# Ordering of the residual-row loads on the ScalarE queue, and of the routing-index step after the stores of the conditioned rows

A Trainium2 kernel in raw Bass, reviewed for correctness before it was run.

## The reference

~~~python
import numpy as np
import jax
import jax.numpy as jnp
def _softmax(x, axis=-1):
    return jax.nn.softmax(x, axis=axis)
def _gelu(x):
    return jax.nn.gelu(x, approximate=True)
def _silu(x):
    return jax.nn.silu(x)
def _sigmoid(x):
    return jax.nn.sigmoid(x)
def _layernorm(x, axis=-1, eps=1e-05):
    m = jnp.mean(x, axis=axis, keepdims=True)
    v = jnp.var(x, axis=axis, keepdims=True)
    return (x - m) / jnp.sqrt(v + eps)
def _scatter_add(tgt, idx, src, axis=0):
    return tgt.at[idx].add(src)
def _segment_sum(src, seg, n):
    return jax.ops.segment_sum(src, seg, n)
kernel_name = 'mk_adaln_ffn_d1_seqx_r4_92a0b3'
def setup_inputs(seed: int=0):
    np.random.seed(seed)
    _w = jnp.asarray
    def _rec_inputs():
        import jax
        import jax.numpy as jnp
        _rk = jax.random.key(seed)
        x = -7.109e-05 + 0.9999 * jax.random.normal(jax.random.fold_in(_rk, 1), (2, 1024, 256), jnp.float32)
        _lenS = 1024 - jax.random.randint(jax.random.fold_in(_rk, 7), (2,), 0, max(1, 1024 // 4) + 1, jnp.int32)
        _lenS2 = 1024 - jax.random.randint(jax.random.fold_in(_rk, 8), (2,), 0, max(1, 1024 // 4) + 1, jnp.int32)
        cond_512 = 0.0061147 + 1.02565 * jax.random.normal(jax.random.fold_in(_rk, 11), (2, 128), jnp.float32)
        return (x, cond_512)
    x, cond_512 = _rec_inputs()
    def _L0_cond_setup():
        import jax, jax.numpy as jnp
        import numpy as np
        W_DIM = 128
        CLAMP = 256.0
        key = jax.random.key(seed)
        ks = jax.random.split(key, 6)
        B, L, C = (8, 2048, 256)
        return {'x': jax.random.normal(ks[0], (B, L, C), dtype=jnp.float32), 'w': jax.random.normal(ks[1], (B, W_DIM), dtype=jnp.float32), 'weight': jax.random.normal(ks[2], (C, C), dtype=jnp.float32), 'bias': jax.random.normal(ks[3], (C,), dtype=jnp.float32), 'affine_w': jax.random.normal(ks[4], (C, W_DIM), dtype=jnp.float32), 'affine_b': jnp.ones((C,), dtype=jnp.float32)}
    _L0_cond_all = _L0_cond_setup()
    _L0_cond_in = {k: v for k, v in _L0_cond_all.items() if k in ('weight', 'bias', 'affine_w', 'affine_b')}
    del _L0_cond_all
    def _L0_ffn_setup():
        import jax, jax.numpy as jnp
        import numpy as np
        E = 8
        K = 2
        D = 256
        F = 256
        B, S = (2, 512)
        key = jax.random.key(seed)
        ks = jax.random.split(key, 8)
        sc = 1.0 / np.sqrt(D)
        scf = 1.0 / np.sqrt(F)
        return {'x': jax.random.normal(ks[0], (B, S, D), dtype=jnp.float32), 'gate_w': jax.random.normal(ks[1], (D, E), dtype=jnp.float32) * sc, 'sw_gate': jax.random.normal(ks[2], (D, F), dtype=jnp.float32) * sc, 'sw_up': jax.random.normal(ks[3], (D, F), dtype=jnp.float32) * sc, 'sw_down': jax.random.normal(ks[4], (F, D), dtype=jnp.float32) * scf, 'ew_gate': jax.random.normal(ks[5], (E, D, F), dtype=jnp.float32) * sc, 'ew_up': jax.random.normal(ks[6], (E, D, F), dtype=jnp.float32) * sc, 'ew_down': jax.random.normal(ks[7], (E, F, D), dtype=jnp.float32) * scf}
    _L0_ffn_all = _L0_ffn_setup()
    _L0_ffn_in = {k: v for k, v in _L0_ffn_all.items() if k in ('gate_w', 'sw_gate', 'sw_up', 'sw_down', 'ew_gate', 'ew_up', 'ew_down')}
    del _L0_ffn_all
    return {'x': x, 'cond_512': cond_512, 'L0_cond_weight': _L0_cond_in['weight'], 'L0_cond_bias': _L0_cond_in['bias'], 'L0_cond_affine_w': _L0_cond_in['affine_w'], 'L0_cond_affine_b': _L0_cond_in['affine_b'], 'L0_ffn_gate_w': _L0_ffn_in['gate_w'], 'L0_ffn_sw_gate': _L0_ffn_in['sw_gate'], 'L0_ffn_sw_up': _L0_ffn_in['sw_up'], 'L0_ffn_sw_down': _L0_ffn_in['sw_down'], 'L0_ffn_ew_gate': _L0_ffn_in['ew_gate'], 'L0_ffn_ew_up': _L0_ffn_in['ew_up'], 'L0_ffn_ew_down': _L0_ffn_in['ew_down']}
def reference(x, cond_512, L0_cond_weight, L0_cond_bias, L0_cond_affine_w, L0_cond_affine_b, L0_ffn_gate_w, L0_ffn_sw_gate, L0_ffn_sw_up, L0_ffn_sw_down, L0_ffn_ew_gate, L0_ffn_ew_up, L0_ffn_ew_down):
    import jax
    import jax.numpy as jnp
    def _L0_cond_ref(x, w, weight, bias, affine_w, affine_b):
        import jax, jax.numpy as jnp
        import numpy as np
        W_DIM = 128
        CLAMP = 256.0
        B, L, C = x.shape
        gain = 1.0 / np.sqrt(W_DIM).astype(np.float32)
        styles = w @ (affine_w * gain).T + affine_b
        ws = weight[None, :, :] * styles[:, None, :]
        dcoefs = jax.lax.rsqrt(jnp.sum(ws * ws, axis=2) + 1e-08)
        xm = x * styles[:, None, :]
        y = jnp.einsum('blc,oc->blo', xm, weight)
        y = y * dcoefs[:, None, :]
        y = jnp.clip(y + bias, -CLAMP, CLAMP)
        return y
    def _L0_ffn_ref(x, gate_w, sw_gate, sw_up, sw_down, ew_gate, ew_up, ew_down):
        import jax, jax.numpy as jnp
        import numpy as np
        E = 8
        K = 2
        D = 256
        F = 256
        B, S = (2, 512)
        b, s, d = x.shape
        xf = x.reshape(-1, d)
        T = xf.shape[0]
        silu = jax.nn.silu
        shared = silu(xf @ sw_gate) * (xf @ sw_up) @ sw_down
        gate = jax.nn.softmax(xf @ gate_w, axis=-1)
        topw, topi = jax.lax.top_k(gate, K)
        topw = topw / (topw.sum(axis=-1, keepdims=True) + 1e-20)
        w = jnp.zeros((T, E), dtype=gate.dtype).at[jnp.arange(T)[:, None], topi].add(topw)
        h = jnp.einsum('td,edf->etf', xf, ew_gate)
        u = jnp.einsum('td,edf->etf', xf, ew_up)
        y = jnp.einsum('etf,efd->etd', silu(h) * u, ew_down)
        routed = jnp.einsum('etd,te->td', y, w)
        return (shared + routed).reshape(b, s, d)
    x = x + _L0_ffn_ref(_L0_cond_ref(x, cond_512, L0_cond_weight, L0_cond_bias, L0_cond_affine_w, L0_cond_affine_b), L0_ffn_gate_w, L0_ffn_sw_gate, L0_ffn_sw_up, L0_ffn_sw_down, L0_ffn_ew_gate, L0_ffn_ew_up, L0_ffn_ew_down)
    return x
_drawn_inputs = setup_inputs
def setup_inputs(seed=0):
    import zlib
    import numpy as np
    out = dict(_drawn_inputs(seed))
    spreads = {'L0_cond_affine_b': (1.0, 0.2)}
    factors = {}
    for name, (base, spread) in spreads.items():
        noise = np.random.default_rng([zlib.crc32(name.encode()), seed]).standard_normal(out[name].shape)
        drawn = base * np.exp(spread * noise) if base else spread * noise
        out[name] = jnp.asarray(drawn.astype(out[name].dtype))
    for name, factor in factors.items():
        out[name] = (out[name] * factor).astype(out[name].dtype)
    return out
~~~

## The kernel before

This version failed with a semaphore race:

~~~text
SemaphoreRace: Activation (I-689) increments semaphore 108:base_in0 from 16 to 32 and is not ordered after Pool (I-184)'s wait for it >= 16, which can be met by Activation (I-660) (incremented it to 16) and also by this update: on hardware the wait may pass after either.
~~~

Parts that the change does not touch are left out, as marked.

~~~python
from contextlib import ExitStack
import concourse.bass as bass
from concourse import mybir
P = 128
F32 = mybir.dt.float32
F32R = mybir.dt.float32r
BF16 = mybir.dt.bfloat16
I32 = mybir.dt.int32
U32 = mybir.dt.uint32
ALU = mybir.AluOpType
ACT = mybir.ActivationFunctionType
AX_X = mybir.AxisListType.X
CLAMP = 256.0
STYLE_DIM = 128
GAIN = float(STYLE_DIM) ** -0.5
DEMOD_EPS = 1e-8
TOPW_EPS = 1e-20
TOP = 2
OUT_OF_RANGE = float(1 << 20)
FAR_BELOW = -3e38
def adaln_moe_ffn(nc, xT, x_rows, small, ffn_w, out, batches, n_experts):
    T, C = x_rows.shape
    KC = C // P
    F = C
    FFN_W = 2 * F + C
    E = n_experts
    NF = E + 1
    TILES = T // P
    GT = 4
    GROUPS = TILES // GT
    PAIRS = TOP * TILES
    ROUTED = PAIRS + E - 1
    SLOTS = 48
    TURNS = ROUTED // 3
    MAPPED = ROUTED + 3
    FRONT = 9
    BEHIND = FRONT + ROUTED
    STEPS = TILES + ROUTED
    R = 3
    INVERT = 2
    INDICES = 3
    ZR = 6
    LOOP = (FRONT + R, BEHIND - R)
    assert FRONT % R == 0 and ROUTED % R == 0 and KC == 2 and GROUPS == 4 and SLOTS >= ROUTED
    at, col = 0, {}
    for name, n in (("affT", C), ("condT", batches), ("affb", KC), ("bias", KC), ("gate", KC * E), ("WT", KC * C)):
        col[name] = slice(at, at + n)
        at += n
    SMALL = at
    HEAD = col["WT"].start
    y_rows = nc.dram_tensor("y_rows", (T, C), F32).ap()
    z_rows = nc.dram_tensor("z_rows", (TOP * T, C), F32).ap()
    with ExitStack() as ctx:
        def sb(name, shape, dt=F32):
            return ctx.enter_context(nc.sbuf_tensor(name, shape, dt))
        def sem(name):
            return ctx.enter_context(nc.semaphore(name))
# ... lines 58 to 89 left out
        with ExitStack() as stage1:
            ws1 = lambda name, shape, dt=F32: stage1.enter_context(nc.sbuf_tensor(name, shape, dt))
# ... lines 92 to 119 left out
        bank = [ctx.enter_context(nc.psum_tensor(f"bank{i}", [P, 512], F32)) for i in range(8)]
# ... lines 121 to 129 left out
        BEFORE, SLOT_AT = 16, 16 + (TILES + 1) * E
# ... lines 131 to 152 left out
        rows_copied = sem("rows_copied")
        y_stored = sems("y_stored", 2)
        logit_mm = sem("logit_mm")
        w_hi_done = sem("w_hi_done")
# ... lines 157 to 181 left out
        z_out = sems("z_out", R)
        shared_added = sem("shared_added")
        z_back = sems("z_back", ZR)
        fin1 = sem("fin1")
# ... lines 186 to 189 left out
        WT = small_sb[:, col["WT"]].rearrange("p (k o) -> p k o", k=KC)
# ... lines 191 to 194 left out
        z_v = z_rows.rearrange("(a n p) c -> p n a c", p=P, a=TOP)
        batch_of = lambda g: g // (GROUPS // batches)
        def routed(n):
            return not isinstance(n, int) or FRONT <= n < BEHIND
# ... lines 199 to 218 left out
        def _(sp):
# ... lines 220 to 224 left out
            def store_y(g):
                sp.wait_ge(rows_copied, 2 * g + 2)
                sp.dma_start(y_v[:, g * GT:(g + 1) * GT, :], y_row[:, g % 2, :, :]).then_inc(y_stored[g % 2], 16)
            sp.dma_start(small_sb[:, 0:HEAD], small[:, 0:HEAD]).then_inc(head_in, 16)
            sp.dma_start(small_sb[:, HEAD:SMALL], small[:, HEAD:SMALL]).then_inc(W_in, 16)
            for g in range(GROUPS):
                load_x(g)
            for g in range(GROUPS):
                store_y(g)
            for slot in range(R):
# ... lines 235 to 244 left out
            for t in range(TILES):
                store(t)
                if t + ZR < TILES:
                    load_z(t + ZR)
            sp.wait_ge(stored, 16 * TILES)
        @block.gpsimd
        def _(pool):
            pool.memset(ones[:, :], 1.0)
            pool.memset(ident[:, :], 0.0).then_inc(consts, 1)
            pool.wait_ge(consts, 1)
            pool.affine_select(out=ident[:, :], in_=ident[:, :], compare_op=ALU.not_equal, fill=1.0,
                               base=0, pattern=[[-1, P]], channel_multiplier=1).then_inc(consts, 1)
            pool.wait_ge(W_in, 16)
            pool.tensor_tensor(W_sq[:, :, :], WT, WT, ALU.mult).then_inc(W_sq_done, 1)
            for e in range(E):
                pool.memset(rank[:, :, e:e + 1], float(E - e))
            pool.memset(ones_b[:, :], 1.0)
            pool.memset(member[:, TILES, :], 0.0)
            pool.memset(picked[:, 0, :], 0.0)
            pool.memset(escan[:, :, :], 0.0).then_inc(iotas, 1)
            pool.iota(iota_map[:, :], [[1, MAPPED]], base=0, channel_multiplier=0,
                      allow_small_or_imprecise_dtypes=True)
            pool.iota(iota_pair[:, :], [[1, PAIRS]], base=1, channel_multiplier=0,
                      allow_small_or_imprecise_dtypes=True)
            pool.iota(part[:, :], [[0, 1]], base=0, channel_multiplier=1,
                      allow_small_or_imprecise_dtypes=True)
            pool.wait_ge(iotas, 1)
            pool.affine_select(out=below[:, :], in_=ones_b[:, :], compare_op=ALU.is_gt, fill=0.0,
                               base=0, pattern=[[1, P]], channel_multiplier=-1).then_inc(iotas, 1)
            def split_w(f):
                pool.wait_ge(w_in[f % 2], 16 * (f // 2 + 1))
                pool.wait_ge(w_hi_done, f + 1)
                pool.tensor_tensor(w_lo[:, f, :, :], w_raw[:, f % 2, :, :], f32(w_hi[:, f, :, :]),
                                   ALU.subtract).then_inc(w_lo_even, 1)
            pool.iota(iota_row[:, :, :], [[1, P], [0, PAIRS]], base=0, channel_multiplier=0,
                      allow_small_or_imprecise_dtypes=True).then_inc(iotas, 1)
            split_w(0)
            pool.iota(iota_slot[:, :, :], [[1, SLOTS], [0, PAIRS]], base=0, channel_multiplier=0,
                      allow_small_or_imprecise_dtypes=True).then_inc(iotas, 1)
            split_w(2)
            split_w(4)
            def shared_lo(n):
                pool.wait_ge(xT_hi_done, n + 1)
                pool.tensor_tensor(xT_s[:, n % R, 1, :, :], base[:, shared_tile(n), :, :],
                                   f32(xT_s[:, n % R, 0, :, :]), ALU.subtract).then_inc(shared_lo_done, 1)
            def add_shared(n):
                t = shared_tile(n)
                pool.wait_ge(z_read, n + 1)
                pool.wait_ge(base_in[t % R], 16 * (t // R + 1))
                pool.tensor_tensor(base_rows[:, t, :], z_sb[:, n % R, :], base_rows[:, t, :],
                                   ALU.add).then_inc(shared_added, 1)
            def gather(n):
                r = slot_tile(n)
                if r >= R:
                    pool.wait_ge(t1_mm, r - R + 1)
                pool.indirect_dma_start(x_in_sb[:, n % R, :], None, y_rows,
                                        bass.IndirectOffsetOnAxis(ap=slot_g[:, r:r + 1], axis=0)
                                        ).then_inc(gathered[n % R], 16)
            def scatter(n):
                pool.wait_ge(z_read, n + 1)
                r = slot_tile(n)
                pool.indirect_dma_start(z_rows, bass.IndirectOffsetOnAxis(ap=slot_s[:, r:r + 1], axis=0),
                                        z_sb[:, n % R, :], None, bounds_check=TOP * T - 1,
                                        oob_is_err=False).then_inc(z_out[n % R], 16)
            for n in range(R):
                shared_lo(n)
            for n in range(STEPS):
                if is_step(n + 3) and not routed(n + 3):
                    shared_lo(n + 3)
                if n + 2 * R < BEHIND and n >= FRONT:
                    gather(n + 2 * R)
                if routed(n):
                    scatter(n)
                else:
                    add_shared(n)
                if n == 1:
                    split_w(6)
                if n == INDICES + 1:
                    pool.wait_ge(slots_done, 1)
                    for slot in range(2):
                        pool.wait_ge(y_stored[slot], 16 * (GROUPS // 2))
                    for m in range(FRONT, FRONT + R):
                        gather(m)
                    split_w(8)
                if FRONT - R <= n < FRONT:
                    gather(n + 2 * R)
                if n == FRONT - 1:
                    pool.wait_ge(slots_done, 2)
        @block.scalar
        def _(act):
            act.wait_ge(consts, 1)
            act.activation(warm[:, :], ones[:, :], ACT.Sqrt)
            def load_w(f):
                if f >= 2:
                    act.wait_ge(w_hi_done, f - 1)
                    wait_split(act, f - 2)
                act.dma_start(w_raw[:, f % 2, :, :], ffn_w[f]).then_inc(w_in[f % 2], 16)
            def split_w(f):
                act.wait_ge(w_in[f % 2], 16 * (f // 2 + 1))
                act.copy(w_hi[:, f, :, :], w_raw[:, f % 2, :, :]).then_inc(w_hi_done, 1)
                if 1 <= f < 7:
                    load_w(f + 1)
            def bias_y(g):
                for k in range(KC):
                    act.wait_ge(cond_mm, g * KC + k + 1)
                    act.activation(base[:, g * GT:(g + 1) * GT, k, :],
                                   y_ps[g % 2][k][:, :].rearrange("p (t m) -> p t m", t=GT), ACT.Identity,
                                   bias=biasT[:, k:k + 1],
                                   scale=demod[:, k, batch_of(g):batch_of(g) + 1]).then_inc(y_biased, 1)
            def copy_rows(g):
                if g >= 2:
                    act.wait_ge(y_stored[g % 2], 16 * (g // 2))
                for h in range(2):
                    act.wait_ge(rows_mm, 2 * g + h + 1)
                    act.copy(y_row[:, g % 2, 2 * h:2 * h + 2, :],
                             rows_ps[h][:, :].rearrange("p (t c) -> p t c", t=2)).then_inc(rows_copied, 1)
            for k in range(KC):
                act.wait_ge(xT_in[0][k], 16)
            load_w(0)
            load_w(1)
            act.wait_ge(demod_done, 1)
            act.activation(dem[:, 1, :, :], dem[:, 0, :, :], ACT.Sqrt).then_inc(demod_sqrt, 1)
            act.wait_ge(demod_done, 5)
            bias_y(0)
            split_w(0)
            bias_y(1)
            split_w(1)
            copy_rows(0)
            split_w(2)
            bias_y(2)
            split_w(3)
            copy_rows(1)
            split_w(4)
            bias_y(3)
            split_w(5)
            copy_rows(2)
            copy_rows(3)
            def xT_hi(n, slot):
                if routed(n):
                    act.wait_ge(t1_mm, slot_tile(n) + 1)
                    source = t1_ps
                else:
                    act.wait_ge(y_clipped, GROUPS)
                    source = base[:, shared_tile(n), :, :]
                if not isinstance(n, int) or n >= R:
                    act.wait_ge(gu_mm, n - R + 1)
                act.copy(xT_s[:, slot, 0, :, :], source).then_inc(xT_hi_done, 1)
            def silu(n, slot):
                act.wait_ge(gu_mm, n + 1)
                if not isinstance(n, int) or n >= R:
                    act.wait_ge(product_done, n - R + 1)
                act.activation(hidden[:, 0, slot, :], gu[slot][:, 0:F], ACT.Silu).then_inc(silu_done, 1)
            def load_base(n):
                t = shared_tile(n)
                act.wait_ge(shared_lo_done, t + 1)
                act.dma_start(base_rows[:, t, :], x_rows_v[:, t, :]).then_inc(base_in[t % R], 16)
            def aT_hi(n):
                act.wait_ge(t2_mm, n + 1)
                act.copy(aT[:, 0, :, :], t2_ps).then_inc(aT_hi_done, 1)
            def read_z(n, slot, turn):
                act.wait_ge(down_mm, n + 1)
                if not isinstance(n, int) or FRONT + R <= n < BEHIND + R:
                    act.wait_ge(z_out[slot], (turn - FRONT // R) * 16)
                elif n >= R:
                    act.wait_ge(shared_added, shared_tile(n - R) + 1)
                act.copy(z_sb[:, slot, :], z_ps).then_inc(z_read, 1)
            def iteration(n, slot, turn):
                aT_hi(n)
                if is_step(n + 3):
                    xT_hi(n + 3, slot)
                if is_step(n + 2):
                    silu(n + 2, (slot + 2) % R)
                    if not routed(n + 2):
                        load_base(n + 2)
                read_z(n, slot, turn)
                if isinstance(n, int) and n in (0, 2, 4):
                    split_w(6 + n // 2)
                if isinstance(n, int) and n == 3:
                    load_w(8)
                if isinstance(n, int) and n == FRONT - R - 1:
                    act.wait_ge(exp_ready, 2)
                    act.activation(prob[:, :, :], less[:, :, :], ACT.Exp).then_inc(exp_done, 1)
                    act.activation(e_pair[:, :, :], picked[:, :, :], ACT.Exp).then_inc(exp_done, 1)
            for n in range(R):
                xT_hi(n, n)
            silu(0, 0)
            silu(1, 1)
            load_base(0)
            load_base(1)
            walk(act, iteration)
        @block.vector
        def _(dve):
            count = [0]
            def link(ins):
                count[0] += 1
                ins.then_inc(rt, 1)
                dve.wait_ge(rt, count[0])
            def scale_x(g):
                for k in range(KC):
                    dve.wait_ge(xT_in[g % 2][k], 16 * (g // 2 + 1))
                    if g >= 2:
                        dve.wait_ge(cond_mm, (g - 1) * KC)
                    dve.tensor_scalar(x_mod[:, g % 2, k, :], x_raw[:, g % 2, k, :],
                                      styles[:, k, batch_of(g):batch_of(g) + 1], None,
                                      ALU.mult).then_inc(x_scaled, 1)
            def clip_y(g):
                dve.wait_ge(y_biased, (g + 1) * KC)
                dve.tensor_scalar(base[:, g * GT:(g + 1) * GT, :, :], base[:, g * GT:(g + 1) * GT, :, :],
                                  CLAMP, -CLAMP, ALU.min, ALU.max).then_inc(y_clipped, 1)
            def split_w(f):
                dve.wait_ge(w_in[f % 2], 16 * (f // 2 + 1))
                dve.wait_ge(w_hi_done, f + 1)
                dve.tensor_tensor(w_lo[:, f, :, :], w_raw[:, f % 2, :, :], f32(w_hi[:, f, :, :]),
                                  ALU.subtract).then_inc(w_lo_odd, 1)
            dve.wait_ge(head_in, 16)
            dve.wait_ge(style_mm, 1)
            for k in range(KC):
                ins = dve.tensor_scalar(styles[:, k, :], style_ps[:, k, :], GAIN, affb[:, k:k + 1],
                                        ALU.mult, ALU.add)
            link(ins)
            dve.tensor_tensor(styles_sq[:, :, :], styles[:, :, :], styles[:, :, :], ALU.mult).then_inc(styles_done, 1)
            scale_x(0)
            v, root, c = (dem[:, i, :, :] for i in range(3))
            dve.wait_ge(demod_mm, 1)
            dve.tensor_scalar(v, demod_ps, DEMOD_EPS, None, ALU.add).then_inc(demod_done, 1)
            dve.wait_ge(demod_sqrt, 1)
            dve.reciprocal(demod[:, :, :], root).then_inc(demod_done, 1)
            dve.wait_ge(demod_done, 2)
            dve.tensor_tensor(c, demod[:, :, :], demod[:, :, :], ALU.mult).then_inc(demod_done, 1)
            dve.wait_ge(demod_done, 3)
            dve.scalar_tensor_tensor(out=c, in0=c, scalar=-0.5, in1=v, op0=ALU.mult, op1=ALU.mult).then_inc(demod_done, 1)
            dve.wait_ge(demod_done, 4)
            dve.scalar_tensor_tensor(out=demod[:, :, :], in0=c, scalar=1.5, in1=demod[:, :, :],
                                     op0=ALU.add, op1=ALU.mult).then_inc(demod_done, 1)
            scale_x(1)
            clip_y(0)
            scale_x(2)
            clip_y(1)
            split_w(1)
            scale_x(3)
            clip_y(2)
            split_w(3)
            clip_y(3)
            split_w(5)
            bc = lambda s: s.unsqueeze(2).broadcast_to([P, TILES, E])
            mx, total, key, rsum = (stat[:, i, :] for i in range(4))
            second = picked[:, 1, :]
            def logits_less_max():
                dve.wait_ge(logit_mm, GROUPS)
                link(dve.tensor_reduce(mx, logit_ps, AX_X, ALU.max))
                dve.tensor_tensor(less[:, :, :], logit_ps, bc(mx), ALU.subtract).then_inc(exp_ready, 1)
                dve.wait_ge(exp_ready, 1)
            def lowest(n):
                h = hit[:, n, :, :]
                link(dve.tensor_reduce(key, h, AX_X, ALU.max))
                link(dve.tensor_tensor(h, h, bc(key), ALU.is_equal))
            def pick_first():
                link(dve.scalar_tensor_tensor(out=hit[:, 0, :, :], in0=less[:, :, :], scalar=0.0,
                                              in1=rank[:, :, :], op0=ALU.is_equal, op1=ALU.mult))
                lowest(0)
            def pick_second():
                link(dve.scalar_tensor_tensor(out=tmp[:, :, :], in0=hit[:, 0, :, :], scalar=FAR_BELOW,
                                              in1=less[:, :, :], op0=ALU.mult, op1=ALU.add))
                dve.tensor_reduce(second, tmp[:, :, :], AX_X, ALU.max).then_inc(exp_ready, 1)
                dve.wait_ge(exp_ready, 2)
                link(dve.tensor_tensor(hit[:, 1, :, :], tmp[:, :, :], bc(second), ALU.is_equal))
                link(dve.tensor_tensor(hit[:, 1, :, :], hit[:, 1, :, :], rank[:, :, :], ALU.mult))
                lowest(1)
            def members():
                dve.tensor_tensor(member[:, 0:TILES, :], hit[:, 0, :, :], hit[:, 1, :, :],
                                  ALU.add).then_inc(member_done, 1)
            def pair_weights():
                dve.wait_ge(exp_done, 2)
                link(dve.tensor_reduce(total, prob[:, :, :], AX_X, ALU.add))
                link(dve.tensor_tensor(rsum, e_pair[:, 0, :], e_pair[:, 1, :], ALU.add))
                link(dve.scalar_tensor_tensor(out=rsum, in0=total, scalar=TOPW_EPS, in1=rsum,
                                              op0=ALU.mult, op1=ALU.add))
                link(dve.reciprocal(rsum, rsum))
                dve.tensor_tensor(w_pair[:, :, :], e_pair[:, :, :],
                                  rsum.unsqueeze(1).broadcast_to([P, TOP, TILES]), ALU.mult).then_inc(weights_done, 1)
            def positions():
                H = E // 2
                dve.wait_ge(before_mm, 1)
                link(dve.tensor_scalar(tiles_i[:, :], before_ps[:, TILES, :], float(P - 1), None, ALU.add))
                link(dve.tensor_scalar(tiles_i[:, :], tiles_i[:, :], 7, None, ALU.logical_shift_right))
                link(dve.tensor_copy(escan[:, 0, H:], tiles_i[:, :]))
                es = 0
                for d in (1, 2, 4):
                    link(dve.tensor_tensor(escan[:, 1 - es, H:], escan[:, es, H:], escan[:, es, H - d:H + E - d], ALU.add))
                    es = 1 - es
                first_tile = escan[:, es, H - 1:H + E - 1]
                link(dve.scalar_tensor_tensor(out=tmp[:, :, :], in0=first_tile.unsqueeze(1).broadcast_to([P, TILES, E]),
                                              scalar=float(P), in1=before_ps[:, 0:TILES, :], op0=ALU.mult, op1=ALU.add))
                link(dve.tensor_tensor(posh[:, :, :, :].rearrange("p a t e -> p a (t e)"),
                                       hit[:, :, :, :].rearrange("p a t e -> p a (t e)"),
                                       tmp[:, :, :].rearrange("p t e -> p (t e)").unsqueeze(1).broadcast_to([P, TOP, TILES * E]),
                                       ALU.mult))
                link(dve.tensor_reduce(pos[:, :], posh[:, :, :, :].rearrange("p a t e -> p (a t) e"), AX_X, ALU.add))
                link(dve.tensor_copy(pos_i[:, 0, :], pos[:, :]))
                dve.tensor_scalar(pos_i[:, 1, :], pos_i[:, 0, :], P - 1, None, ALU.bitwise_and)
                link(dve.tensor_scalar(pos_i[:, 2, :], pos_i[:, 0, :], 7, None, ALU.logical_shift_right))
                dve.tensor_copy(pos_lo[:, :], pos_i[:, 1, :])
                link(dve.tensor_copy(pos_hi[:, :], pos_i[:, 2, :]))
                return es
            over_slots = lambda m: m.unsqueeze(1).broadcast_to([P, SLOTS, PAIRS])
            def one_hot_tiles():
                link(dve.tensor_tensor(one_hi[:, :, :], iota_slot[:, :, :], over_slots(pos_hi[:, :]), ALU.is_equal))
                dve.tensor_tensor(pay[:, 0, :, :], one_hi[:, :, :], over_slots(iota_pair[:, :]), ALU.mult).then_inc(one_hot_done, 1)
                dve.tensor_scalar(pay[:, 1, :, :], one_hi[:, :, :], part[:, 0:1], None, ALU.mult).then_inc(one_hot_done, 1)
            def one_hot_rows(a, b):
                dve.tensor_tensor(one_lo[:, a:b, :], iota_row[:, a:b, :],
                                  pos_lo[:, :].unsqueeze(1).broadcast_to([P, b - a, PAIRS]),
                                  ALU.is_equal).then_inc(one_hot_done, 1)
            def slot_indices():
                dve.wait_ge(slots_mm, 1)
                link(dve.tensor_copy(slot_f[:, 1, :], slot_ps[:, 1, :]))
                link(dve.scalar_tensor_tensor(out=slot_f[:, 0, :], in0=slot_ps[:, 0, :], scalar=float(P),
                                              in1=slot_f[:, 1, :], op0=ALU.mult, op1=ALU.add))
                link(dve.tensor_scalar(slot_f[:, 2, :], slot_f[:, 0, :], float(T + P), float(-T), ALU.is_ge, ALU.mult))
                link(dve.scalar_tensor_tensor(out=slot_f[:, 2, :], in0=slot_f[:, 0, :], scalar=float(-P),
                                              in1=slot_f[:, 2, :], op0=ALU.add, op1=ALU.add))
                dve.tensor_scalar(slot_g[:, :], slot_f[:, 2, :], 0.0, None, ALU.max).then_inc(slots_done, 1)
                link(dve.tensor_scalar(slot_f[:, 3, :], slot_f[:, 0, :], float(P), OUT_OF_RANGE, ALU.is_lt, ALU.mult))
                dve.scalar_tensor_tensor(out=slot_s[:, :], in0=slot_f[:, 0, :], scalar=float(-P),
                                         in1=slot_f[:, 3, :], op0=ALU.add, op1=ALU.add).then_inc(slots_done, 1)
            def expert_map(es):
                H = E // 2
                link(dve.tensor_tensor(emap_c[:, :, :], iota_map[:, :].unsqueeze(2).broadcast_to([P, MAPPED, E]),
                                       escan[:, es, H:].unsqueeze(1).broadcast_to([P, MAPPED, E]), ALU.is_ge))
                link(dve.tensor_reduce(emap_f[:, :], emap_c[:, :, :], AX_X, ALU.add))
                link(dve.tensor_scalar(emap_f[:, :], emap_f[:, :], float(E - 1), 1.0, ALU.min, ALU.add))
                at_step = lambda j: emap_f[:, (j // R) * R:(j // R) * R + ROUTED].rearrange(
                    "p (t r) -> p t r", r=R)[:, :, j % R]
                link(dve.scalar_tensor_tensor(out=packs[:, 0, :], in0=at_step(4), scalar=16.0, in1=at_step(3),
                                              op0=ALU.mult, op1=ALU.add))
                link(dve.scalar_tensor_tensor(out=packs[:, 1, :], in0=packs[:, 0, :], scalar=16.0, in1=at_step(2),
                                              op0=ALU.mult, op1=ALU.add))
                link(dve.scalar_tensor_tensor(out=packs[:, 0, :], in0=packs[:, 1, :], scalar=16.0, in1=at_step(1),
                                              op0=ALU.mult, op1=ALU.add))
                dve.scalar_tensor_tensor(out=packs_i[:, :], in0=packs[:, 0, :], scalar=16.0, in1=at_step(0),
                                         op0=ALU.mult, op1=ALU.add).then_inc(emap_done, 1)
            def xT_lo(n, slot):
                dve.wait_ge(xT_hi_done, n + 1)
                dve.tensor_tensor(xT_s[:, slot, 1, :, :], t1_ps, f32(xT_s[:, slot, 0, :, :]),
                                  ALU.subtract).then_inc(routed_lo_done, 1)
            def product(n, slot):
                dve.wait_ge(silu_done, n + 1)
                dve.tensor_tensor(hidden[:, 1, slot, :], gu[slot][:, F:2 * F], hidden[:, 0, slot, :],
                                  ALU.mult).then_inc(product_done, 1)
            def aT_lo(n):
                dve.wait_ge(aT_hi_done, n + 1)
                dve.tensor_tensor(aT[:, 1, :, :], t2_ps, f32(aT[:, 0, :, :]), ALU.subtract).then_inc(aT_lo_done, 1)
            def add_choices(t):
                dve.wait_ge(z_back[t % ZR], 16 * (t // ZR + 1))
                dve.wait_ge(shared_added, t + 1)
                dve.scalar_tensor_tensor(out=base_rows[:, t, :], in0=z_in[:, t % ZR, 0, :], scalar=w_pair[:, 0, t:t + 1],
                                         in1=base_rows[:, t, :], op0=ALU.mult, op1=ALU.add).then_inc(fin1, 1)
                dve.wait_ge(fin1, t + 1)
                dve.scalar_tensor_tensor(out=base_rows[:, t, :], in0=z_in[:, t % ZR, 1, :], scalar=w_pair[:, 1, t:t + 1],
                                         in1=base_rows[:, t, :], op0=ALU.mult, op1=ALU.add).then_inc(fin2, 1)
            es_at = []
            def routing(n):
                if n == 0:
                    es_at.append(positions())
                    one_hot_tiles()
                elif n == 1:
                    dve.wait_ge(iotas, 3)
                    one_hot_rows(0, P // 2)
                    one_hot_rows(P // 2, P)
                elif n == INDICES:
                    slot_indices()
                elif n == INDICES + 1:
                    expert_map(es_at[0])
                    split_w(7)
                elif n == FRONT - 1:
                    pair_weights()
            def iteration(n, slot, turn):
                aT_lo(n)
                if is_step(n + 3) and routed(n + 3):
                    xT_lo(n + 3, slot)
                if is_step(n + 2):
                    product(n + 2, (slot + 2) % R)
                if isinstance(n, int) and n < FRONT:
                    routing(n)
            dve.wait_ge(iotas, 4)
            logits_less_max()
            pick_first()
            pick_second()
            members()
            product(0, 0)
            product(1, 1)
            walk(dve, iteration)
            dve.wait_ge(weights_done, 1)
            for t in range(TILES):
                add_choices(t)
        @block.tensor
        def _(pe):
            def three_pass(out_ap, s_hi, s_lo, m_hi, m_lo, first, last):
                pe.matmul(out_ap, s_hi, m_hi, start=first, stop=False)
                pe.matmul(out_ap, s_hi, m_lo, start=False, stop=False)
                return pe.matmul(out_ap, s_lo, m_hi, start=False, stop=last)
            pe.wait_ge(head_in, 16)
            for k in range(KC):
                ins = pe.matmul(style_ps[:, k, :], affT[:, k * P:(k + 1) * P], condT, start=True, stop=True)
            ins.then_inc(style_mm, 1)
            def demod_sums():
                pe.wait_ge(W_sq_done, 1)
                pe.wait_ge(styles_done, 1)
                for o in range(KC):
                    for k in range(KC):
                        ins = pe.matmul(demod_ps[:, o, :], W_sq[:, k, o * P:(o + 1) * P], styles_sq[:, k, :],
                                        start=(k == 0), stop=(k == KC - 1))
                ins.then_inc(demod_mm, 1)
            def cond(g):
                for o in range(KC):
                    if g >= 2:
                        pe.wait_ge(y_biased, (g - 2) * KC + o + 1)
                    for k in range(KC):
                        pe.wait_ge(x_scaled, g * KC + k + 1)
                        ins = pe.matmul(y_ps[g % 2][o][:, :], WT[:, k, o * P:(o + 1) * P], x_mod[:, g % 2, k, :],
                                        start=(k == 0), stop=(k == KC - 1))
                    ins.then_inc(cond_mm, 1)
            def rows(g):
                pe.wait_ge(y_clipped, g + 1)
                for h in range(2):
                    if g >= 1:
                        pe.wait_ge(rows_copied, 2 * (g - 1) + h + 1)
                    for j in range(2):
                        for k in range(KC):
                            ins = pe.transpose(rows_ps[h][:, j * C + k * P:j * C + (k + 1) * P],
                                               base[:, g * GT + 2 * h + j, k, :], ident[:, :])
                    ins.then_inc(rows_mm, 1)
            def logits(g):
                for t in range(g * GT, (g + 1) * GT):
                    for k in range(KC):
                        ins = pe.matmul(logit_bank[:, t * E:(t + TILES) * E].rearrange("p (t e) -> p t e", t=TILES),
                                        base[:, t, k, :], gate_w[:, k, :].unsqueeze(1).broadcast_to([P, TILES, E]),
                                        start=(k == 0), stop=(k == KC - 1))
                ins.then_inc(logit_mm, 1)
            pe.wait_ge(W_in, 16)
            demod_sums()
            pe.wait_ge(consts, 2)
            cond(0)
            cond(1)
            for g in range(GROUPS):
                rows(g)
                logits(g)
                if g + 2 < GROUPS:
                    cond(g + 2)
            def t1(n, slot, turn):
                pe.wait_ge(gathered[slot], (turn - FRONT // R + 1) * 16)
                if not isinstance(n, int) or n > FRONT:
                    pe.wait_ge(routed_lo_done, slot_tile(n))
                for k in range(KC):
                    ins = pe.transpose(t1_ps[:, k, :], x_in_sb[:, slot, k * P:(k + 1) * P], ident[:, :])
                ins.then_inc(t1_mm, 1)
            pack = pe.alloc_register("expert_pack")
            def load_pack(routed_turn):
                pe.reg_load(pack, packs_i[0:1, bass.ds(routed_turn, 1)])
            def unpack():
                word = pe.snap(pack)
                return [nc.s_assert_within(pe.snap((word >> (4 * j)) & 15), 1, E,
                                          skip_runtime_bounds_check_because="expert_map() bounds them to 1..E")
                        for j in range(R + 2)]
            def gate_up(n, slot, f):
                if routed(n):
                    pe.wait_ge(routed_lo_done, slot_tile(n) + 1)
                else:
                    pe.wait_ge(shared_lo_done, shared_tile(n) + 1)
                if not isinstance(n, int) or n >= R:
# ... lines 715 to 768 left out
            prefixes()
            pe.wait_ge(rows_copied, 2 * GROUPS)
            routed_from, routed_to = FRONT // R, BEHIND // R
            for n in range(FRONT - R):
# ... lines 773 to 791 left out
_OUT = "out_dram"
def kernel(**inputs):
# ... lines 794 to 798 left out
    B, L, C = x.shape
    E = a["L0_ffn_gate_w"].shape[1]
# ... lines 801 to 810 left out
    aps = {n: nc.dram_tensor(n, v.shape, mybir.dt.from_np(v.dtype), kind="ExternalInput").ap()
           for n, v in arrays.items()}
    out = nc.dram_tensor(_OUT, (B * L, C), F32, kind="ExternalOutput").ap()
# ... lines 814 to 817 left out
~~~

## The change

The residual rows for each shared tile are loaded from the ScalarE queue into `base_rows`, with three rotating completion semaphores `base_in`. The change makes each load from the fourth tile on wait until GpSimd has finished the shared add of the tile that last used the same semaphore. It also makes the VectorE index step wait until every store of the conditioned rows has landed, so that what VectorE writes from there on comes after those stores. Both waits use counters that the kernel already keeps.

~~~diff
--- before.py
+++ after.py
@@ -396,8 +396,10 @@
                 act.activation(hidden[:, 0, slot, :], gu[slot][:, 0:F], ACT.Silu).then_inc(silu_done, 1)
             def load_base(n):
                 t = shared_tile(n)
                 act.wait_ge(shared_lo_done, t + 1)
+                if t >= R:
+                    act.wait_ge(shared_added, t - R + 1)
                 act.dma_start(base_rows[:, t, :], x_rows_v[:, t, :]).then_inc(base_in[t % R], 16)
             def aT_hi(n):
                 act.wait_ge(t2_mm, n + 1)
                 act.copy(aT[:, 0, :, :], t2_ps).then_inc(aT_hi_done, 1)
@@ -555,8 +557,10 @@
                 dve.tensor_tensor(one_lo[:, a:b, :], iota_row[:, a:b, :],
                                   pos_lo[:, :].unsqueeze(1).broadcast_to([P, b - a, PAIRS]),
                                   ALU.is_equal).then_inc(one_hot_done, 1)
             def slot_indices():
+                for slot in range(2):
+                    dve.wait_ge(y_stored[slot], 16 * (GROUPS // 2))
                 dve.wait_ge(slots_mm, 1)
                 link(dve.tensor_copy(slot_f[:, 1, :], slot_ps[:, 1, :]))
                 link(dve.scalar_tensor_tensor(out=slot_f[:, 0, :], in0=slot_ps[:, 0, :], scalar=float(P),
                                               in1=slot_f[:, 1, :], op0=ALU.mult, op1=ALU.add))
~~~

## The check

The check is the build for the chip, then a run in the instruction-level simulator with its race detector on. The run must end, and the outputs must be finite and agree with the reference within bounds. The ways it can end:

A. it passes
B. a data race: two accesses to the same memory (SBUF, PSUM or DRAM) that nothing orders, a PSUM bank conflict among them
C. a semaphore race: a wait that different increments can meet, or an increment or clear that is not ordered with a wait and can change what the wait sees
D. deadlock or hang: instructions wait on each other for ever, whether the build finds the cycle, the simulator stops, or the run times out
E. NaN or inf turns up in an output or on the way
F. wrong values: finite, but they differ from the reference by more than the check allows
G. a read of memory that was never written or still holds another tile's data, or an access out of bounds
H. the build refuses the kernel: no space, an operand or instruction that the hardware rules do not allow, or a check of the builder such as low-precision accumulation
I. the chip stops the program with an error

## The review, before the run

**The reported race, `base_in`.** `load_base(n)` adds 16 to `base_in[t % R]`. The only visible waiter is `add_shared`, with `16 * (t // R + 1)`. With R = 3, tile 3 reuses tile 0's semaphore. The new line waits for `shared_added >= t - R + 1`, which is 1 for t = 3.

`shared_added` is raised only by the add that follows the `base_in` wait on GpSimd, and tiles are added in order 0..15. Count t-R+1 therefore means that tile t-R's wait has passed. This holds across the routed gap: steps 48..54 are tiles 9..15, and tile 12 waits for 10 adds, the tenth being step 48. The index is exact, not one short.

**Deadlock from the new ScalarE wait.**
- In iteration n, `load_base(n+2)` needs n adds. The last is `add_shared(n-1)`, which needs `z_read >= n` from `read_z(n-1)`, one iteration earlier. Its own base load was issued in iteration n-3.
- GpSimd step n-1 first runs `shared_lo(n+2)`, which needs `xT_hi(n+2)`, also ScalarE iteration n-1.
- The tight trip is iteration 6. Tile 8 needs 6 adds, so GpSimd must get past its step-4 block: `slots_done`, `y_stored`, three gathers and `split_w(8)`.
- `w_hi_done >= 9` comes from ScalarE iteration 4. `slots_done` comes from VectorE iteration 3. `xT_hi(9)` in iteration 6 already needed the first of those gathers through `t1_mm`. No cycle appears.
- In the tail, tiles 9, 10 and 11 need 7, 8 and 9 adds, all from the front part. Tiles 12 to 15 each need an add one iteration back.
- `load_base` is reached only with a Python integer n. The dynamic loop ends at 45, and there n+2 is still routed.

**The new VectorE wait.** Each `y_stored` slot gets two stores, so 32 is its final value and is reachable. The stores wait only on `rows_copied`, which ScalarE completes before its walk. Nothing in that chain waits on VectorE's iteration 3. The wait for 16 in `copy_rows(2)` and `copy_rows(3)` precedes the `rows_copied` count that releases the next store on that slot, so this semaphore stays ordered too.

**Other DMA semaphores.**
- `gathered`: `gather(n)` waits for `t1_mm` of the tile three back, after PE's wait.
- `z_out`: `scatter(n)` waits for `z_read >= n+1`, after `read_z(n)` waited on the previous scatter. The final value is 13·16 = 208, and steps 48..50 ask for 208.
- `w_in`: `load_w(f)` waits for both the high copy and `wait_split` of f-2.
- `stored` is waited on only at its total.
- `xT_in` has a second waiter, ScalarE's early `act.wait_ge(xT_in[0][k], 16)`. The body of `load_x` is not shown. The earlier run got well past this point without a report on it.

**Data hazards.**
- `base_rows[:, t]` appears to share memory with `base`. `shared_lo_done >= t+1` covers the GpSimd read and, through `xT_hi_done`, the ScalarE read. PE's earlier reads are covered by the preceding `silu` wait on `gu_mm`.
- `z_sb`: reuse waits on `shared_added` or `z_out`, with the switches at steps 12 and 51 correct.
- `x_in_sb`: reuse waits on `t1_mm`.
- `y_rows`: all gathers follow both full `y_stored` waits.
- `add_choices` waits for `z_back`, `shared_added` and `fin1`.

**Numerics and bounds.** The change touches no arithmetic. 32 + 7 = 39 routed tiles cover the worst split. Empty slots gather row 0, and their scatter falls out of bounds.

**Least trusted place.** The hidden SBUF layout. The second wait suggests that something VectorE writes from `slot_indices` on, such as `w_lo[:, 7]` or the map scratch, lies over `y_row`. If a tensor written earlier also lies there, for example by `one_hot_rows` in iteration 1, the wait comes too late. Later steps were also unproven, since the earlier run stopped at the fourth base load.

Chances: A 0.63, B 0.12, C 0.10, D 0.04, E 0.01, F 0.05, G 0.02, H 0.02, I 0.01.

Forecast: A

## The result

The version passed the check.

## Why

The earlier run decides the first point. `base_in[t % R]` with R = 3 is raised on slot 0 for tile 0 (to 16) and tile 3 (to 32). The Pool wait for 16 on that slot is tile 0's `add_shared`. By that count I-660 is `load_base(0)`, I-689 is `load_base(3)`, and I-184 holds tile 0's wait.

**Why the old wait fell short.** `load_base(3)` waited for `shared_lo_done >= 4`. On GpSimd `shared_lo(3)` runs in step 0, and `add_shared(0)` comes after it in that step. The count could therefore arrive before tile 0's `base_in` wait had passed. ScalarE did wait on `shared_added` already, in `read_z`, but `read_z(3)` is in iteration 3 while `load_base(3)` is in iteration 1.

**Why the new wait is enough.** `shared_added` is raised by the add that follows the `base_in` wait, and adds go in tile order. `act.wait_ge(shared_added, t - R + 1)` thus means that the wait of tile t-R, the previous user of the slot, is over.

The routed steps do not disturb the count. Tile 12 asks for 10 adds, and the tenth is tile 9's, at step 48.

**Small slips on either side.** With `t - R`, tile 3 would wait for 0 and the same report would be expected (not run).

With `t - R + 2`, iteration n on ScalarE would reach `load_base(n + 2)` wanting n+1 adds, with `read_z(n)` after it in code order. The add n+1 waits for `z_read >= n + 1`, which `read_z(n)` raises. ScalarE would wait for GpSimd and GpSimd for ScalarE, from iteration 1 on (not run).

**No deadlock as written.** `load_base(n + 2)` in the front part needs n adds. The last is `add_shared(n - 1)`, fed by `read_z(n - 1)` one iteration earlier.

In iteration 6 the sixth add lies behind GpSimd's step-4 block. That block needs `slots_done` from VectorE iteration 3 and `w_hi_done >= 9` from ScalarE iteration 4. Both come earlier, and the run ended.

**The VectorE wait.** Each `y_stored` slot gets two stores, so 32 is its last value and only the second store can meet it. The stores need `rows_copied` up to 8, and `copy_rows(3)` stands before ScalarE's walk.

A wait for 16 would leave the second store of each slot unordered with VectorE.

**What the evidence does not settle.** The first version stopped at the fourth base load, and both edits came together, so no run shows the second wait to be needed.

Before it, GpSimd waited on `y_stored` for its gathers, and no line shown orders VectorE's index step behind the second store of each slot. That fits a tensor written from `slot_indices` on lying over `y_row`. The lines that place these tensors are left out, so this is inference. The pass does show that the detector found nothing to report over the whole run.

## On a chip

No chip run is shown, so speed and on-chip accuracy are open. The Trainium skill's page "ScalarE: Activation LUTs" gives `Exp` and `Sqrt` table errors well above fp32 rounding, and this kernel uses both, so agreement within the bounds would have to be measured there.

## The review in hindsight

The forecast was right. The step that decided it was "`shared_added` is raised only by the add that follows the `base_in` wait on GpSimd, and tiles are added in order 0..15", together with the count for t = 3 just before it and for tile 12 across the routed steps after it. That closes the reported race on every reuse of the slot, not only the one the tool named.

The deadlock trace was the other half. It placed the needed add one iteration back and checked the one trip, iteration 6, where GpSimd's step-4 block stands in between.

One gap is real. The review never says why `shared_lo_done >= t + 1` was not already enough. The two lines in GpSimd's step, `shared_lo(n + 3)` before `add_shared(n)`, show that the old wait stopped just ahead of the place that matters. Without them a reader learns why the new wait is enough, but not where the old one fell short. Its doubt about the layout under `y_row` was fair, since those lines are left out.

## What to carry to other kernels

When several DMAs share a rotating semaphore, a new one that nothing else holds back until the old one has landed must be ordered after the wait on the old count, not merely after some earlier instruction of the waiting engine. The Trainium skill's page "DMA: Bandwidth & Descriptors" says that a later DMA's increments can fill an earlier DMA's count. Pick a counter that is raised after that wait, then count the first reuse and every place where the step numbering jumps. Check the new wait for a cycle too: trace what the instruction that raises the counter, and those ahead of it in its own queue, wait for, through every engine on the way, and see that whatever the waiting engine supplies to that chain stands earlier on the waiting engine.
